# A change to a kernel

A Trainium2 kernel in raw Bass. Each change is traced through the code before it is run; then its result is given, and at the end why.

## The inputs

The reference program's inputs, by name, type and shape:

~~~text
x: float32 [2, 512, 512]
ctx_1024: float32 [2, 1024, 256]
mask_BxS2_bf1: bool [2, 1024]
L0_attn_Wq: float32 [512, 2048]
L0_attn_Wk: float32 [512, 2048]
L0_attn_Wv: float32 [512, 2048]
L0_attn_Wo: float32 [2048, 512]
L0_xattn_Wq: float32 [512, 2048]
L0_xattn_Wk: float32 [256, 2048]
L0_xattn_Wv: float32 [256, 2048]
L0_xattn_Wo: float32 [2048, 512]
L0_xattn_gq: float32 [128]
L0_xattn_gk: float32 [128]
L0_ffn_gate_up_proj: float32 [4, 512, 1024]
L0_ffn_down_proj: float32 [4, 512, 512]
L1_attn_W_K: float32 [16, 128, 512]
L1_attn_W_Q: float32 [16, 128, 512]
L1_attn_W_V: float32 [16, 128, 512]
L1_attn_W_O: float32 [512, 2048]
L1_xattn_Wq: float32 [512, 2048]
L1_xattn_Wk: float32 [256, 1024]
L1_xattn_Wv: float32 [256, 1024]
L1_xattn_Wo: float32 [2048, 512]
L1_ffn_w_gate: float32 [1408, 512]
L1_ffn_w_up: float32 [1408, 512]
L1_ffn_w_down: float32 [512, 1408]
L1_ffn_up_reorder_index: int32 [512]
L1_ffn_down_reorder_index: int32 [1408]
~~~

## The kernel

This version passes the check below. Parts that the changes do not touch are left out, as marked.

~~~python
import numpy as np
import concourse.bass as bass
from concourse import mybir
from contextlib import ExitStack
F32, BF16, U8, I32 = mybir.dt.float32, mybir.dt.bfloat16, mybir.dt.uint8, mybir.dt.int32
ALU = mybir.AluOpType
ACT = mybir.ActivationFunctionType
AX = mybir.AxisListType
B, S, D, H, HD, SC, DC = 2, 512, 512, 16, 128, 1024, 256
P = 128
TOK = B * S
UNITS = B * H
QT = S // P
NT = TOK // P
XC, CC = D // P, DC // P
NEG = -1.0e30
EPS = 1e-5
ISQ = float(1.0 / np.sqrt(HD))
CREDIT = 8
class Layer:
    def __init__(self, name, kv, chunks, causal=False, rope=False, rms=False, gqa=False, masked=False):
        self.name, self.kv, self.chunks = name, kv, chunks
        self.causal, self.rope, self.rms, self.gqa, self.masked = causal, rope, rms, gqa, masked
        self.halves = kv // 512
        self.kt = kv // P
    def head(self, n):
        return 2 * (n // 4) + (n % 2 if self.gqa else n % 4 // 2)
    def batch(self, n):
        return n % 4 // 2 if self.gqa else n % 2
    def kvslot(self, n):
        return n // 2 % 2 if self.gqa else n % 2
    def new_kv(self, n):
        return not self.gqa or n % 2 == 0
    def jobs(self, n, qt):
        proj, pv = -1 <= n < UNITS - 1, n >= 1
        kv = self.new_kv(n + 1)
        if self.rms:
            plan = [[("K", 0)], [("KN", 0), ("K", 1)], [("KN", 1), ("Q", 0), ("PV", 0)], [("QN", 0), ("V", 0), ("V", 1)]]
        elif self.halves == 2:
            plan = [[("K", 0)], [("K", 1)], [("Q", 0), ("PV", 0)], [("V", 0), ("V", 1)]]
            if not kv:
                plan = [[("Q", 0)], [], [("PV", 0)], []]
        else:
            plan = [[("Q", 0)], [("K", 0)], [("PV", 0)], [("V", 0)]]
        return [j for j in plan[qt] if (pv if j[0] == "PV" else proj)]
    def job_list(self, n):
        return [j for qt in range(QT) for j in self.jobs(n, qt)]
    def before(self, n, qt=0, kinds=("K", "KN", "Q", "QN", "PV", "V")):
        return (sum(j[0] in kinds for m in range(-1, n) for j in self.job_list(m))
                + sum(j[0] in kinds for q in range(qt) for j in self.jobs(n, q)))
LAYERS = [Layer("self0", S, XC, causal=True, rope=True), Layer("cross0", SC, CC, rms=True),
          Layer("self1", S, XC, causal=True), Layer("cross1", SC, CC, gqa=True, masked=True)]
FFN_I, E = 512, 4
FI = 1408
IT = FI // P
STAGES = ["self0", "cross0", "ffn0", "self1", "cross1", "ffn1"]
FP8_MAX = 448.0
BY_ACT = ("K", "Q", "PV", "V")
def build(nc, a, out):
    ctx = ExitStack()
    with ctx:
        def sb(name, shape, dt, where=ctx):
            return where.enter_context(nc.sbuf_tensor(name, shape, dt))
        sem = lambda name: ctx.enter_context(nc.semaphore(name))
        xf = sb("xf", [P, NT, D], F32)
        xT = [sb(f"xT_{s}", [P, XC, TOK], BF16) for s in ("hi", "lo")]
        cT = [sb(f"cT_{s}", [P, CC, B * SC], BF16) for s in ("hi", "lo")]
        oT = [sb(f"oT_{s}", [P, H, TOK], BF16) for s in ("hi", "lo")]
        raw_q = sb("raw_q", [P, 2, 512], F32)
        raw_kv = sb("raw_kv", [P, 2, 1024], F32)
        wq = [sb(f"wq_{s}", [P, 2, XC, HD], BF16) for s in ("hi", "lo")]
        wkv = [sb(f"wkv_{s}", [P, 2, 2 * XC * HD], BF16) for s in ("hi", "lo")]
# ... lines 73 to 82 left out
        ps = ctx.enter_context(nc.psum_tensor("ps", [P, 8, 512], F32))
        S_BANK, T_BANK, M_BANK = 0, 4, 6
        w_in = [sem("w_in0"), sem("w_in1")]
        x_in, const_in, const_ok = sem("x_in"), sem("const_in"), sem("const_ok")
        w_split = sem("w_split")
        pool_seq, dve_seq = sem("pool_seq"), sem("dve_seq")
        job_mm, job_hi, job_lo = sem("job_mm"), sem("job_hi"), sem("job_lo")
# ... lines 90 to 93 left out
        y_mm, y_add, ln_var, ln_rstd, ln_x = sem("y_mm"), sem("y_add"), sem("ln_var"), sem("ln_rstd"), sem("ln_x")
# ... lines 95 to 99 left out
        gu_mm, silu_ok, prod_ok, inter_hi, inter_lo = (sem(x) for x in ("gu_mm", "silu_ok", "prod_ok", "inter_hi", "inter_lo"))
        idx_in, row_in0, row_in1, rowd_in, row_y, q_m, q_w, q_ok, q_mm, q_T, diag_ok, diag_mm, diag_cp = (
            sem(x) for x in ("idx_in", "row_in0", "row_in1", "rowd_in", "row_y", "q_m", "q_w", "q_ok", "q_mm", "q_T", "diag_ok", "diag_mm", "diag_cp"))
        fg_mm, fu_mm, g_ok, u_ok, fs_ok, fy_ok = (sem(x) for x in ("fg_mm", "fu_mm", "g_ok", "u_ok", "fs_ok", "fy_ok"))
        idb_ok = sem("idb_ok")
        row_in = [row_in0, row_in1]
        by_name = {L.name: L for L in LAYERS}
        names = STAGES
        stages = [by_name.get(n) for n in names]
        ledger, c = [], dict(job=0, hi=0, lo=CREDIT, sq=0, nrm=0, rope=0, s=0, x=0, split=0, win0=0, win1=0, ln=0, seq=0)
        for L in stages:
# ... lines 111 to 131 left out
        def units(engine, unit):
            unit(0, None)
            with engine.Fori(0, 7) as it:
                for i in range(4):
                    unit(1 + i, it)
            for n in range(UNITS - 3, UNITS):
                unit(n, None)
        def at(f, n, it):
            return f(n) if it is None else it * (f(n + 4) - f(n)) + f(n)
        scope = []
        mem = []
        for li, L in enumerate(stages):
# ... lines 144 to 154 left out
            if names[li] == "ffn1":
                m["idx"] = sb("idx", [P, IT], I32, s)
                m["row"] = sb("row", [P, 2, FI], F32, s)
                m["M"] = sb("M", [P, 2, FI], F32, s)
                m["Q"] = sb("Q", [P, 2, FI], BF16, s)
                m["SG"] = sb("SG", [P, FI], F32, s)
                m["U"] = sb("U", [P, FI], F32, s)
                m["sB"] = sb("sB", [P, 2 * FI + D], F32, s)
                m["diag"] = sb("diag", [P, 2, P], F32, s)
                m["mx"] = sb("mxq", [P, 64], F32, s)
# ... lines 165 to 192 left out
                m["gg"] = sb("gg", [P, 1], F32, s)
            if L.masked:
                m["m8"] = sb("m8", [P, B, SC], U8, s)
                m["mb"] = sb("mb", [P, B, SC], BF16, s)
# ... lines 197 to 199 left out
        def tiles(name):
            if name == "ffn0":
                return [(4 * b + e, 4 + 2 * (e % 2) + b) for e in range(E) for b in range(B)]
            if name == "ffn1":
                return [(t, 7) for t in range(NT)]
            return [(t, t) for t in range(NT)]
        WJ = [("g", t) for t in range(IT)] + [("u", t) for t in range(IT)] + [("d", t) for t in range(D // P)]
        QJ = WJ + [("x", 0)]
        for t in range(NT):
            QJ += ([("x", t + 1)] if t + 1 < NT else []) + [("t", t)]
        QN = {j: k for k, j in enumerate(QJ)}
        width = lambda kind: FI if kind in ("d", "t") else D
        CH = [(0, 512), (512, 1024), (1024, FI)]
        block = ctx.enter_context(nc.Block())
        @block.sync
        def _(sp):
            sp.dma_start(xf[:, :, :], a["x"].rearrange("b (p e) d -> p b e d", e=4)).then_inc(x_in, 16)
            for li, L in enumerate(stages):
                if names[li] == "ffn0":
                    m = mem[li]
                    sp.wait_ge(ln_x, NT * li)
                    for e in range(E):
                        if e:
                            sp.wait_ge(gu_lo, e)
# ... lines 224 to 228 left out
                if names[li] == "ffn1":
                    m = mem[li]
                    sp.wait_ge(ln_x, NT * li)
                    sp.dma_start(m["idx"][:, :], a["didx"]).then_inc(idx_in, 16)
                    for t in range(D // P):
# ... lines 234 to 239 left out
                if L.rope:
                    sp.dma_start(mem[li]["cos"][:, :], a["cos"]).then_inc(const_in, 16)
                    sp.dma_start(mem[li]["sin"][:, :], a["sin"]).then_inc(const_in, 16)
                if L.name == "cross0":
                    for k in range(4):
                        sp.wait_ge(w_split, base - 4 + k - 1)
                        sp.dma_start(raw_kv[:, k % 2, :], a["ctxT"][:, k, :]).then_inc(w_in[k % 2], 16)
                    sp.wait_ge(ln_x, NT * li)
                    sp.dma_start(mem[li]["g"][:, :], a["gqk"]).then_inc(const_in, 16)
                if L.masked:
                    sp.wait_ge(ln_x, NT * li)
                    sp.dma_start(mem[li]["m8"][:, :, :], a["mask"].partition_broadcast(P)).then_inc(const_in, 16)
                cols = 2 * L.chunks * HD
                def qkv(g, j, free):
                    if free is not None:
                        sp.wait_ge(w_split, free)
                    sp.dma_start(raw_q[:, j, :], a["wq" + L.name][bass.ds(2 * g + j, 1), :, :].rearrange("o p n -> p (o n)")).then_inc(w_in[j], 16)
                    if not L.gqa:
                        sp.dma_start(raw_kv[:, j, 0:cols], a["wkv" + L.name][bass.ds(2 * g + j, 1), :, :].rearrange("o p n -> p (o n)")).then_inc(w_in[j], 16)
                    elif j == 0:
                        sp.dma_start(raw_kv[:, j, 0:cols], a["wkv" + L.name][bass.ds(g, 1), :, :].rearrange("o p n -> p (o n)")).then_inc(w_in[j], 16)
                for j in range(2):
                    qkv(0, j, None if li == 0 else base + j - 1)
                with sp.Fori(1, H // 2) as g:
                    for j in range(2):
                        qkv(g, j, g * 2 + (base + j - 1))
                with sp.Fori(0, H // 2) as g:
                    for j in range(2):
                        sp.wait_ge(w_split, g * 2 + (base + H + j - 1))
                        sp.dma_start(raw_q[:, j, :], a["wo" + L.name][bass.ds(2 * g + j, 1), :, :].rearrange("o p n -> p (o n)")).then_inc(w_in[j], 16)
            sp.wait_ge(ln_x, NT * len(stages))
            sp.dma_start(out.rearrange("b (p e) d -> p b e d", e=4), xf[:, :, :]).then_inc(out_ok, 16)
            sp.wait_ge(out_ok, 16)
        @block.gpsimd
        def _(pool):
            nseq = [0]
            def own(ins):
                nseq[0] += 1
                ins.then_inc(pool_seq, 1)
                pool.wait_ge(pool_seq, nseq[0])
            own(nc.gpsimd.memset(ident[:, :], 0.0))
            nc.gpsimd.affine_select(out=ident[:, :], in_=ident[:, :], compare_op=ALU.not_equal, fill=1.0,
                                    base=0, pattern=[[-1, P]], channel_multiplier=1).then_inc(const_ok, 1)
            own(nc.gpsimd.memset(causal_bias[:, :], 0.0))
            nc.gpsimd.affine_select(out=causal_bias[:, :], in_=causal_bias[:, :], compare_op=ALU.is_ge, fill=NEG,
                                    base=384, pattern=[[-1, 512]], channel_multiplier=1).then_inc(const_ok, 1)
            nc.gpsimd.memset(half_neg[:, :], -0.5).then_inc(const_ok, 1)
            nc.gpsimd.memset(ones[:, :], 1.0).then_inc(const_ok, 1)
            pool.wait_ge(const_ok, 4)
            def split_item(pairs, waits, item):
                for s, v in waits:
                    pool.wait_ge(s, v)
                pool.nop(nofuse=True)
                for dst, src in pairs:
                    last = nc.gpsimd.tensor_scalar(dst[0], src, 1.0, 1.0, ALU.mult, ALU.mult)
                last.then_inc(w_hi, 1)
                pool.wait_ge(w_hi, item)
                for dst, src in pairs:
                    last = nc.gpsimd.tensor_tensor(dst[1], src, dst[0], ALU.subtract)
                last.then_inc(w_split, 1)
            for li, L in enumerate(stages):
                c, m = ledger[li], mem[li]
                def inv_std(k):
                    t = tiles(names[li])[k][0]
                    pool.wait_ge(ln_var, c["ln"] + k + 1)
                    own(nc.gpsimd.tensor_scalar(rstd[:, t:t + 1], mv[:, t, 1:2], EPS, None, ALU.add))
                    nc.gpsimd.tensor_tensor(rstd[:, t:t + 1], rstd[:, t:t + 1], half_neg[:, 0:1], ALU.pow).then_inc(ln_rstd, 1)
                if names[li] == "ffn0":
                    def gu_low(e):
                        pool.wait_ge(gu_hi, e + 1)
                        nc.gpsimd.tensor_tensor(m["gu"][1][:, e % 2, :, :], m["raw_gu"][:, :, :], m["gu"][0][:, e % 2, :, :], ALU.subtract).then_inc(gu_lo, 1)
                    gu_low(0)
                    gu_low(1)
                    for e in range(E + 1):
                        if e:
                            inv_std(2 * e - 2)
                            inv_std(2 * e - 1)
                        if e + 2 < E:
                            gu_low(e + 2)
                    continue
                if names[li] == "ffn1":
                    pool.wait_ge(idx_in, 16)
                    nc.gpsimd.tensor_scalar(m["idb"][:, :], ident[:, :], 1.0, 1.0, ALU.mult, ALU.mult).then_inc(idb_ok, 1)
                    def gather(k):
                        kind, t = QJ[k]
                        nc.gpsimd.indirect_dma_start(out=m["row"][:, k % 2, 0:D], out_offset=None, in_=a["wgate" if kind == "g" else "wup"],
                                                     in_offset=bass.IndirectOffsetOnAxis(ap=m["idx"][:, t:t + 1].bitcast(mybir.dt.uint32), axis=0)).then_inc(row_in[k % 2], 16)
                    gather(0)
                    gather(1)
                    for k, (kind, t) in enumerate(QJ):
                        w = width(kind)
                        y, M = m["row"][:, k % 2, 0:w], m["M"][:, k % 2, 0:w]
                        pool.wait_ge(q_m, k + 1)
                        nc.gpsimd.tensor_tensor(y, y, M, ALU.add).then_inc(q_w, 1)
                        if k >= 2:
                            pool.wait_ge(q_mm, k - 1)
                        pool.wait_ge(q_w, k + 1)
                        nc.gpsimd.tensor_tensor(m["Q"][:, k % 2, 0:w], y, M, ALU.subtract).then_inc(q_ok, 1)
                        if k + 2 < 2 * IT:
                            pool.wait_ge(q_ok, k + 1)
                            gather(k + 2)
                        if kind == "t" and t:
                            inv_std(t - 1)
                    inv_std(NT - 1)
                    continue
                cols = 2 * L.chunks * HD
                pT = m["pT"]
                if L.name == "cross0":
                    for k in range(4):
                        half, chunk = k // 2, k % 2
                        sl = slice(half * SC, (half + 1) * SC)
                        split_item([((cT[0][:, chunk, sl], cT[1][:, chunk, sl]), raw_kv[:, k % 2, :])],
                                   [(w_in[k % 2], c[f"win{k % 2}"] - 32 + 16 * (k // 2 + 1))], c["split"] - 4 + k + 1)
                    pool.wait_ge(const_in, 48)
                    nc.gpsimd.tensor_tensor(m["gg"][:, :], m["g"][:, 0:1], m["g"][:, 1:2], ALU.mult).then_inc(const_ok, 1)
                if L.masked:
                    pool.wait_ge(const_in, 64)
                    nc.gpsimd.tensor_scalar(m["mb"][:, :, :], m["m8"][:, :, :], -NEG, NEG, ALU.mult, ALU.add).then_inc(const_ok, 1)
                def split_qkv(j, value, used, item):
                    pairs = [((wq[0][:, j, :, :].rearrange("p c d -> p (c d)"), wq[1][:, j, :, :].rearrange("p c d -> p (c d)")), raw_q[:, j, :])]
                    if not L.gqa or j == 0:
                        pairs.append(((wkv[0][:, j, 0:cols], wkv[1][:, j, 0:cols]), raw_kv[:, j, 0:cols]))
                    split_item(pairs, [(w_in[j], value)] + ([(job_mm, used)] if used is not None else []), item)
                for j in range(2):
                    split_qkv(j, c[f"win{j}"] + (32 if j == 0 or not L.gqa else 16), c["job"] if li else None, c["split"] + j + 1)
                def query_norms(n, it, qt, jobs):
                    for x, (kind, _) in enumerate(jobs):
                        if kind == "QN":
                            pool.wait_ge(job_lo, at(lambda n: c["lo"] + L.before(n, qt) + x + 1, n, it))
                            r = m["nq"][:, (n + 1) % 2, :]
                            nc.gpsimd.tensor_tensor(r, r, half_neg[:, 0:QT], ALU.pow).then_inc(q_norm, 1)
                def rope(n, it, qt, jobs):
                    for x, (kind, _) in enumerate(jobs):
                        if kind not in ("K", "Q"):
                            continue
                        r = ("Q", "K").index(kind)
                        hi = lambda n: c["hi"] + L.before(n, qt, BY_ACT) + x + 1
                        lo = lambda n: c["lo"] + L.before(n, qt) + x + 1
                        pool.wait_ge(job_hi, at(hi, n, it))
                        nc.gpsimd.tensor_tensor(m["swap"][:, r, :], m["swap"][:, r, :], m["sin"][:, :], ALU.mult).then_inc(rope_mul, 1)
                        pool.wait_ge(rope_mul, at(lambda n: c["rope"] + 2 * (n + 1) + r + 1, n, it))
                        pool.wait_ge(job_lo, at(lo, n, it))
                        nc.gpsimd.tensor_tensor(m["rot"][:, r, :], m["rot"][:, r, :], m["swap"][:, r, :], ALU.add).then_inc(rope_sum, 1)
                def unit(n, it):
                    if n % 4 >= 2 and n // 4 < H // 2 - 1:
# ... lines 385 to 388 left out
                    for qt in range(QT):
                        w = P * (qt + 1) if L.causal else L.kv
                        s = lambda n: c["s"] + QT * n + qt + 1
                        pool.wait_ge(r_inv, at(s, n, it))
                        pool.nop(nofuse=True)
                        nc.gpsimd.tensor_scalar(m["p"][:, qt % 2, 0:w], m["p"][:, qt % 2, 0:w], ri[:, qt % 2:qt % 2 + 1], 1.0,
                                                ALU.mult, ALU.mult).then_inc(p_norm, 1)
                        if L.rope:
                            rope(n, it, qt, L.jobs(n, qt))
# ... lines 398 to 405 left out
                for slot in range(2):
                    n_pv = c["job"] + (L.before(UNITS) if slot == 0 else L.before(UNITS + 1))
                    pool.wait_ge(job_mm, n_pv)
                    for k in range(8):
                        h, j = 8 * slot + k, k % 2
                        win = c[f"win{j}"] + 16 * (H // 2) * (1 if L.gqa and j == 1 else 2) + 16 * (h // 2 + 1)
                        split_item([((pT[0][:, slot, k, :], pT[1][:, slot, k, :]), raw_q[:, j, :])], [(w_in[j], win)], c["split"] + H + h + 1)
                for t in range(NT):
                    inv_std(t)
        @block.scalar
        def _(act):
            def x_part(n, t, bank):
                act.wait_ge(x_mm, n + 1)
                b, e = t // 4, t % 4
                nc.scalar.activation(xT[0][:, :, b * S + e:(b + 1) * S:4], ps[:, bank, :].rearrange("p (c n) -> p c n", c=XC), ACT.Copy).then_inc(x_hi, 1)
            for t in range(NT):
                x_part(t, t, t)
            for li, L in enumerate(stages):
                c, m = ledger[li], mem[li]
                if names[li] == "ffn0":
                    def weights_hi(e):
                        if e >= 2:
                            act.wait_ge(y_mm, c["ln"] + 2 * (e - 1))
                        act.wait_ge(gu_in, 16 * (e + 1))
                        nc.scalar.activation(m["gu"][0][:, e % 2, :, :], m["raw_gu"][:, :, :], ACT.Copy).then_inc(gu_hi, 1)
                        act.wait_ge(d_in, 16 * (e + 1))
                        nc.scalar.activation(m["d"][0][:, e % 2, :, :], m["raw_d"][:, :, :], ACT.Copy).then_inc(d_hi, 1)
                    weights_hi(0)
                    weights_hi(1)
                    for e in range(E + 2):
                        if e < E:
                            for i in range(4):
                                act.wait_ge(gu_mm, 4 * e + i + 1)
                                if e:
                                    act.wait_ge(prod_ok, 4 * (e - 1) + i + 1)
                                nc.scalar.activation(m["sg"][:, i, :], ps[:, i, 0:TOK // E], ACT.Silu).then_inc(silu_ok, 1)
                            act.wait_ge(prod_ok, 4 * (e + 1))
                            nc.scalar.activation(m["in"][0][:, e % 2, :, :], m["pr"][:, :, :], ACT.Copy).then_inc(inter_hi, 1)
# ... lines 444 to 449 left out
                if names[li] == "ffn1":
                    for k, (kind, t) in enumerate(QJ):
                        if kind == "t":
                            act.wait_ge(g_ok, t + 1)
                            sx = m["sc"][:, QN[("x", t)]:QN[("x", t)] + 1]
                            nc.scalar.activation(m["SG"][:, :], m["SG"][:, :], ACT.Silu, scale=sx).then_inc(fs_ok, 1)
                        act.wait_ge(q_mm, k + 1)
                        lo = ps[:, 6, :].bitcast(BF16).rearrange("p (c n) -> p c n", n=P)
# ... lines 458 to 505 left out
                def key_norms(n, it, qt, jobs):
                    for x, (kind, half) in enumerate(jobs):
                        if (kind, half) == ("KN", 1):
                            act.wait_ge(job_lo, at(lambda n: c["lo"] + L.before(n, qt) + x + 1, n, it))
                            r = m["rk"][:, (n + 1) % 2, :]
                            nc.scalar.activation(r, r, ACT.Ln).then_inc(k_log, 1)
                            act.wait_ge(k_log, at(lambda n: n + 2, n, it))
                            nc.scalar.activation(r, r, ACT.Exp, scale=-0.5).then_inc(k_norm, 1)
                def rotated(n, it, qt, jobs):
                    for kind, _ in jobs:
                        if kind in ("K", "Q"):
                            r = ("Q", "K").index(kind)
                            act.wait_ge(rope_sum, at(lambda n: c["rope"] + 2 * (n + 1) + r + 1, n, it))
                            nc.scalar.activation(m[kind.lower()][0][:, (n + 1) % 2, :], m["rot"][:, r, :], ACT.Copy).then_inc(rope_hi, 1)
                def turned(n, it, qt):
                    for half in range(L.halves):
                        blocks = qt + 1 if L.causal else 4
                        idx = lambda n: c["x"] + (QT * n + qt) * L.halves + half
                        act.wait_ge(t_mm, at(lambda n: idx(n) + 1, n, it))
                        bank = ps[:, T_BANK + idx(n) % 2, 0:blocks * P].rearrange("p (k q) -> p k q", q=P)
                        nc.scalar.activation(m["pT"][0][:, n % 2, 4 * half:4 * half + blocks, qt * P:qt * P + P], bank, ACT.Copy).then_inc(t_hi, 1)
# ... lines 527 to 558 left out
        def _(dve):
            nseq = [0]
            def own(ins):
                nseq[0] += 1
                ins.then_inc(dve_seq, 1)
                dve.wait_ge(dve_seq, nseq[0])
# ... lines 565 to 567 left out
            def x_part(n, t, bank):
                dve.wait_ge(x_hi, n + 1)
                b, e = t // 4, t % 4
                sl = slice(b * S + e, (b + 1) * S, 4)
                nc.vector.tensor_tensor(xT[1][:, :, sl], ps[:, bank, :].rearrange("p (c n) -> p c n", c=XC), xT[0][:, :, sl], ALU.subtract).then_inc(x_lo, 1)
            for t in range(NT):
                x_part(t, t, t)
            for li, L in enumerate(stages):
# ... lines 576 to 590 left out
                def normalise(k):
                    t = tiles(names[li])[k][0]
                    dve.wait_ge(ln_rstd, c["ln"] + k + 1)
                    dve.wait_ge(ln_var, c["ln"] + k + 1)
                    nc.vector.tensor_scalar(xf[:, t, :], xf[:, t, :], mv[:, t, 0:1], rstd[:, t:t + 1], ALU.subtract, ALU.mult).then_inc(ln_x, 1)
                if names[li] == "ffn0":
                    def down_low(e):
                        dve.wait_ge(d_hi, e + 1)
                        nc.vector.tensor_tensor(m["d"][1][:, e % 2, :, :], m["raw_d"][:, :, :], m["d"][0][:, e % 2, :, :], ALU.subtract).then_inc(d_lo, 1)
                    down_low(0)
                    down_low(1)
                    for e in range(E + 2):
                        if e < E:
                            for i in range(4):
                                dve.wait_ge(silu_ok, 4 * e + i + 1)
                                if e:
                                    dve.wait_ge(inter_hi, e)
                                    dve.wait_ge(inter_lo, e)
                                nc.vector.tensor_tensor(m["pr"][:, i, :], ps[:, i, TOK // E:2 * TOK // E], m["sg"][:, i, :], ALU.mult).then_inc(prod_ok, 1)
                            dve.wait_ge(inter_hi, e + 1)
                            nc.vector.tensor_tensor(m["in"][1][:, e % 2, :, :], m["pr"][:, :, :], m["in"][0][:, e % 2, :, :], ALU.subtract).then_inc(inter_lo, 1)
# ... lines 612 to 622 left out
                if names[li] == "ffn1":
                    for k, (kind, t) in enumerate(QJ):
# ... lines 625 to 632 left out
                        elif kind == "t":
                            if t == 0:
                                dve.wait_ge(diag_cp, len(WJ))
                            dve.wait_ge(fg_mm, t + 1)
                            if t:
                                dve.wait_ge(row_y, 2 * t)
                            nc.vector.tensor_tensor(m["SG"][:, :], ps[:, 0:3, :].rearrange("p a n -> p (a n)")[:, 0:FI], m["sB"][:, 0:FI], ALU.mult).then_inc(g_ok, 1)
                            dve.wait_ge(fu_mm, t + 1)
                            nc.vector.tensor_tensor(m["U"][:, :], ps[:, 3:6, :].rearrange("p a n -> p (a n)")[:, 0:FI], m["sB"][:, FI:2 * FI], ALU.mult).then_inc(u_ok, 1)
                            dve.wait_ge(fs_ok, t + 1)
                            dve.wait_ge(u_ok, t + 1)
                            sx = m["sc"][:, QN[("x", t)]:QN[("x", t)] + 1]
                            nc.vector.scalar_tensor_tensor(out=y, in0=m["U"][:, :], scalar=sx, in1=m["SG"][:, :], op0=ALU.mult, op1=ALU.mult).then_inc(row_y, 2)
                            dve.wait_ge(row_y, 2 * t + 2)
                        src = xf[:, t, :] if kind == "x" else y
                        own(nc.vector.tensor_reduce(m["mx"][:, col], src, AX.X, ALU.max, apply_absolute_value=True))
                        nc.vector.tensor_scalar(m["sc"][:, col], m["mx"][:, col], 1.0 / FP8_MAX, None, ALU.mult)
                        own(nc.vector.reciprocal(m["r"][:, col], m["mx"][:, col]))
                        own(nc.vector.tensor_scalar(y, src, m["r"][:, col], FP8_MAX, ALU.mult, ALU.mult))
                        own(nc.vector.tensor_scalar(M.bitcast(I32), y.bitcast(I32), 0x7F800000, None, ALU.bitwise_and))
                        nc.vector.tensor_scalar(M, M, 2.0 ** -6, 1.5 * 2.0 ** 20, ALU.max, ALU.mult).then_inc(q_m, 1)
                        if kind in "gud":
                            if k >= 2:
                                dve.wait_ge(diag_mm, k - 1)
                            nc.vector.tensor_scalar(m["diag"][:, k % 2, :], ident[:, :], m["sc"][:, col], None, ALU.mult).then_inc(diag_ok, 1)
                        if kind == "t" and t:
                            residual(t - 1)
# ... lines 660 to 663 left out
                def job_parts(n, it, qt, jobs):
                    u = n + 1
                    for x, (kind, half) in enumerate(jobs):
# ... lines 667 to 670 left out
                        else:
                            dve.wait_ge(job_mm, at(lambda n: c["job"] + L.before(n, qt) + x + 1, n, it))
                        if kind == "PV":
                            h = at(L.head, n - 1, it)
# ... lines 675 to 677 left out
                            if L.masked:
                                nc.vector.scalar_tensor_tensor(out=o, in0=src, scalar=m["any"][:, pb:pb + 1], in1=hi, op0=ALU.mult, op1=ALU.subtract).then_inc(job_lo, 1)
                            else:
                                nc.vector.tensor_tensor(o, src, hi, ALU.subtract).then_inc(job_lo, 1)
# ... lines 682 to 696 left out
                                nc.vector.scalar_tensor_tensor(out=o, in0=bank, scalar=m["gg"][:, 0:1], in1=hi, op0=ALU.mult, op1=ALU.subtract).then_inc(job_lo, 1)
                            else:
                                nc.vector.tensor_tensor(o, bank, hi, ALU.subtract).then_inc(job_lo, 1)
                def rotated(n, it, qt, jobs):
                    for kind, _ in jobs:
                        if kind in ("K", "Q"):
                            r = ("Q", "K").index(kind)
                            dve.wait_ge(rope_hi, at(lambda n: c["rope"] + 2 * (n + 1) + r + 1, n, it))
                            o, hi = (m[kind.lower()][k][:, (n + 1) % 2, :] for k in (1, 0))
                            nc.vector.tensor_tensor(o, m["rot"][:, r, :], hi, ALU.subtract).then_inc(rope_lo, 1)
                def turned(n, it, qt):
                    for half in range(L.halves):
                        blocks = qt + 1 if L.causal else 4
                        idx = lambda n: c["x"] + (QT * n + qt) * L.halves + half
                        dve.wait_ge(t_hi, at(lambda n: idx(n) + 1, n, it))
                        bank = ps[:, T_BANK + idx(n) % 2, 0:blocks * P].rearrange("p (k q) -> p k q", q=P)
                        o, hi = (m["pT"][k][:, n % 2, 4 * half:4 * half + blocks, qt * P:qt * P + P] for k in (1, 0))
                        nc.vector.tensor_tensor(o, bank, hi, ALU.subtract).then_inc(t_lo, 1)
# ... lines 715 to 723 left out
                        ins = nc.vector.tensor_tensor_reduce(in1=m["mb"][:, L.batch(n), :], scale=-ISQ, op0=ALU.add, **kw)
# ... lines 725 to 734 left out
                def unit(n, it):
                    for qt in range(QT):
                        scores(n, it, qt)
                        dve.wait_ge(p_exp, at(lambda n: c["s"] + QT * n + qt + 1, n, it))
                        nc.vector.reciprocal(ri[:, qt % 2:qt % 2 + 1], rs[:, qt % 2:qt % 2 + 1]).then_inc(r_inv, 1)
                        job_parts(n, it, qt, L.jobs(n, qt))
                        if L.rope and qt > 0:
                            rotated(n, it, qt - 1, L.jobs(n, qt - 1))
                        if qt > 0:
                            turned(n, it, qt - 1)
                        elif n > 0:
                            turned(n - 1, it, QT - 1)
# ... lines 747 to 771 left out
        def _(pe):
            def three(o, l, r, first, last):
                nc.tensor.matmul(o, l(0), r(0), start=first, stop=False)
                nc.tensor.matmul(o, l(0), r(1), start=False, stop=False)
                return nc.tensor.matmul(o, l(1), r(0), start=False, stop=last)
            def turn_x(t, bank):
                for ch in range(XC):
                    last = nc.tensor.transpose(ps[:, bank, ch * P:ch * P + P], xf[:, t, ch * P:ch * P + P], ident[:, :])
                last.then_inc(x_mm, 1)
# ... lines 781 to 784 left out
            for li, L in enumerate(stages):
                c, m = ledger[li], mem[li]
                if names[li] == "ffn0":
                    pe.wait_ge(x_lo, c["ln"] + NT)
                    n = TOK // E
                    for e in range(E + 2):
# ... lines 791 to 801 left out
                        if e >= 2:
                            for k in (2 * e - 4, 2 * e - 3):
                                pe.wait_ge(ln_x, c["ln"] + k + 1)
                                turn_x(*tiles("ffn0")[k])
                        if 1 <= e <= E:
# ... lines 807 to 816 left out
                if names[li] == "ffn1":
                    def turn_q(k):
                        kind, t = QJ[k]
                        pe.wait_ge(q_ok, k + 1)
                        if k:
                            pe.wait_ge(q_T, k)
                        if kind == "t" and t:
                            pe.wait_ge(fy_ok, t)
                        for blk in range(width(kind) // P):
                            bank = ps[:, 6 + blk // 8, :].bitcast(BF16)
                            last = nc.tensor.transpose(bank[:, blk % 8 * P:blk % 8 * P + P], m["Q"][:, k % 2, blk * P:blk * P + P], m["idb"][:, :])
                        last.then_inc(q_mm, 1)
                        if kind in "gud":
                            pe.wait_ge(diag_ok, k + 1)
                            if k:
                                pe.wait_ge(diag_cp, k)
                            nc.tensor.matmul(ps[:, 5, 0:P], ones[:, :], m["diag"][:, k % 2, :], start=True, stop=True).then_inc(diag_mm, 1)
                    pe.wait_ge(idb_ok, 1)
                    pe.wait_ge(x_lo, c["ln"] + NT)
                    for k in range(len(WJ) + 1):
                        turn_q(k)
                    pe.wait_ge(diag_cp, len(WJ))
                    for t in range(NT):
                        pe.wait_ge(q_T, QN[("x", t)] + 1)
                        if t:
                            pe.wait_ge(u_ok, t)
                        for part, done in ((0, fg_mm), (1, fu_mm)):
                            for n, (lo, hi) in enumerate(CH):
                                for ch in range(XC):
                                    last = nc.tensor.matmul(ps[:, 3 * part + n, 0:hi - lo], m["qxT"][:, t % 2, ch, :], m["wT"][:, part * XC + ch, lo:hi], start=ch == 0, stop=ch == XC - 1)
                            last.then_inc(done, 1)
                        if t + 1 < NT:
                            turn_q(QN[("x", t + 1)])
                        turn_q(QN[("t", t)])
                        pe.wait_ge(q_T, QN[("t", t)] + 1)
                        for i in range(IT):
                            last = nc.tensor.matmul(ps[:, 7, :], m["qtT"][:, t % 2, i, :], m["wdT"][:, i, :], start=i == 0, stop=i == IT - 1)
                        last.then_inc(y_mm, 1)
                    continue
                src = xT if L.chunks == XC else cT
                def job(n, it, qt, x, kind, half):
                    b, u = L.batch(n + 1), n + 1
                    bank = ps[:, M_BANK + (L.before(n, qt) + x) % 2, :]
                    pe.wait_ge(job_lo, at(lambda n: c["lo"] + L.before(n, qt) + x - 1, n, it))
                    if kind in ("Q", "K", "V"):
                        pe.wait_ge(w_split, at(lambda n: c["split"] + L.head(n + 1) + 1, n, it))
                    j = L.head(u) % 2
                    w = lambda part, seg, ch: wkv[part][:, j if not L.gqa else 0, (seg * L.chunks + ch) * HD:(seg * L.chunks + ch + 1) * HD]
                    span = S if L.chunks == XC else SC
                    if kind == "Q":
                        for ch in range(XC):
                            last = three(bank, lambda k: wq[k][:, j, ch, :], lambda k: xT[k][:, ch, b * S:(b + 1) * S], ch == 0, ch == XC - 1)
                    elif kind == "K":
                        o = b * span + half * 512
                        for ch in range(L.chunks):
                            last = three(bank, lambda k: w(k, 0, ch), lambda k: src[k][:, ch, o:o + 512], ch == 0, ch == L.chunks - 1)
                    elif kind == "V":
                        for t in range(4):
                            o = b * span + half * 512 + t * P
                            for ch in range(L.chunks):
                                last = three(bank[:, t * P:t * P + P], lambda k: src[k][:, ch, o:o + P], lambda k: w(k, 1, ch), ch == 0, ch == L.chunks - 1)
                    elif kind == "KN":
                        pe.wait_ge(sq_ok, at(lambda n: c["sq"] + 3 * (n + 1) + half + 1, n, it))
                        last = nc.tensor.matmul(bank, ones[:, :], m["sq"][:, :], start=True, stop=True)
                    elif kind == "QN":
                        pe.wait_ge(sq_ok, at(lambda n: c["sq"] + 3 * (n + 1) + 3, n, it))
                        for q in range(QT):
                            last = nc.tensor.matmul(bank[:, q:q + 1], m["sq"][:, q * P:q * P + P], ones[:, 0:1], start=True, stop=True)
                    else:
                        v, pT = L.kvslot(n - 1), (n - 1) % 2
                        pe.wait_ge(t_lo, at(lambda n: CREDIT + c["x"] + QT * n * L.halves, n, it))
                        for kt in range(L.kt):
                            q0 = kt * P if L.causal else 0
                            last = three(bank[:, q0:S], lambda k: m["v"][k][:, v, kt, :], lambda k: m["pT"][k][:, pT, kt, q0:S], kt == 0, kt == L.kt - 1)
                    last.then_inc(job_mm, 1)
                def turn(n, it, qt):
                    pe.wait_ge(p_norm, at(lambda n: c["s"] + QT * n + qt + 1, n, it))
                    for half in range(L.halves):
                        idx = lambda n: c["x"] + (QT * n + qt) * L.halves + half
                        pe.wait_ge(t_lo, at(lambda n: CREDIT + idx(n) - 1, n, it))
                        for k in range(qt + 1 if L.causal else 4):
                            kk = (4 * half + k) * P
                            last = nc.tensor.transpose(ps[:, T_BANK + idx(n) % 2, k * P:k * P + P], m["p"][:, qt % 2, kk:kk + P], ident[:, :])
                        last.then_inc(t_mm, 1)
# ... lines 901 to 928 left out
                def project(t, h, first, last):
                    b, e = t // 4, t % 4
                    cols = slice(b * S + e, (b + 1) * S, 4)
                    return three(ps[:, t, :], lambda k: oT[k][:, h, cols], lambda k: m["pT"][k][:, h // 8, h % 8, :], first, last)
# ... lines 933 to 945 left out
def kernel(**inputs):
# ... lines 947 to 950 left out
    def heads(w, chunks, perm=None):
        w = _np.asarray(w).reshape(chunks, P, -1, HD)
        if perm is not None:
            w = w[..., perm]
        return w.transpose(2, 1, 0, 3)
    def kv(k, v):
        k = _np.concatenate([k, v], axis=2)
        return k.reshape(k.shape[0], P, -1)
# ... lines 959 to 989 left out
    args = {k[3:]: nc.dram_tensor(k, v.shape, _mybir.dt.from_np(v.dtype), kind="ExternalInput").ap() for k, v in arrays.items()}
    o = nc.dram_tensor("out_0", (B, S, D), _mybir.dt.float32, kind="ExternalOutput").ap()
# ... lines 992 to 995 left out
~~~

## The check

Each version is built for the chip and then run in the instruction-level simulator with its race detector on. The run must end, and the outputs must be finite and agree with the reference within bounds. A version can fail by a data race, a semaphore race, a deadlock, NaN or inf, wrong values, a read of memory that it has not written, or a refusal by the build. The simulator fills memory that was never written with NaN and refuses most reads of bytes that still belong to an earlier tile. The race detector takes semaphore waits and drains, with what follows from them, as order. Queue order serves between TensorE's matmuls and transposes, except in the row-tile case below; on another engine it does not order a compute instruction's write after an earlier compute instruction's read, whatever the distance. It also counts as data races, when nothing orders them, two engines on one PSUM bank and 32-partition quadrant, reads included; two matmuls from different row tiles of one tiling mode into one bank and quadrant; and two Pool instructions in which different Q7 cores both read or both write the same 16 partitions, the cores being counted from each operand's start partition. A wait on an engine's compute instruction covers its earlier compute instructions. Most reads of SBUF or PSUM bytes last written under another tensor's name are refused, padding included.

## Change 1, to the kernel above

~~~diff
--- before.py
+++ after.py
@@ -100,7 +100,7 @@
         gu_mm, silu_ok, prod_ok, inter_hi, inter_lo = (sem(x) for x in ("gu_mm", "silu_ok", "prod_ok", "inter_hi", "inter_lo"))
         idx_in, row_in0, row_in1, rowd_in, row_y, q_m, q_w, q_ok, q_mm, q_T, diag_ok, diag_mm, diag_cp = (
             sem(x) for x in ("idx_in", "row_in0", "row_in1", "rowd_in", "row_y", "q_m", "q_w", "q_ok", "q_mm", "q_T", "diag_ok", "diag_mm", "diag_cp"))
-        fg_mm, fu_mm, g_ok, u_ok, fs_ok, fy_ok = (sem(x) for x in ("fg_mm", "fu_mm", "g_ok", "u_ok", "fs_ok", "fy_ok"))
+        fg_mm, fu_mm, g_ok, gs_ok, fs_ok, fy_ok = (sem(x) for x in ("fg_mm", "fu_mm", "g_ok", "gs_ok", "fs_ok", "fy_ok"))
         idb_ok = sem("idb_ok")
         row_in = [row_in0, row_in1]
         by_name = {L.name: L for L in LAYERS}
@@ -158,7 +158,6 @@
                 m["M"] = sb("M", [P, 2, FI], F32, s)
                 m["Q"] = sb("Q", [P, 2, FI], BF16, s)
                 m["SG"] = sb("SG", [P, FI], F32, s)
-                m["U"] = sb("U", [P, FI], F32, s)
                 m["sB"] = sb("sB", [P, 2 * FI + D], F32, s)
                 m["diag"] = sb("diag", [P, 2, P], F32, s)
                 m["mx"] = sb("mxq", [P, 64], F32, s)
@@ -217,7 +216,7 @@
             for li, L in enumerate(stages):
                 if names[li] == "ffn0":
                     m = mem[li]
-                    sp.wait_ge(ln_x, NT * li)
+                    sp.wait_ge(job_mm, ledger[li]["job"])
                     for e in range(E):
                         if e:
                             sp.wait_ge(gu_lo, e)
@@ -244,11 +243,6 @@
                     for k in range(4):
                         sp.wait_ge(w_split, base - 4 + k - 1)
                         sp.dma_start(raw_kv[:, k % 2, :], a["ctxT"][:, k, :]).then_inc(w_in[k % 2], 16)
-                    sp.wait_ge(ln_x, NT * li)
-                    sp.dma_start(mem[li]["g"][:, :], a["gqk"]).then_inc(const_in, 16)
-                if L.masked:
-                    sp.wait_ge(ln_x, NT * li)
-                    sp.dma_start(mem[li]["m8"][:, :, :], a["mask"].partition_broadcast(P)).then_inc(const_in, 16)
                 cols = 2 * L.chunks * HD
                 def qkv(g, j, free):
                     if free is not None:
@@ -260,6 +254,12 @@
                         sp.dma_start(raw_kv[:, j, 0:cols], a["wkv" + L.name][bass.ds(g, 1), :, :].rearrange("o p n -> p (o n)")).then_inc(w_in[j], 16)
                 for j in range(2):
                     qkv(0, j, None if li == 0 else base + j - 1)
+                if L.rms:
+                    sp.wait_ge(ln_x, NT * li)
+                    sp.dma_start(mem[li]["g"][:, :], a["gqk"]).then_inc(const_in, 16)
+                if L.masked:
+                    sp.wait_ge(ln_x, NT * li)
+                    sp.dma_start(mem[li]["m8"][:, :, :], a["mask"].partition_broadcast(P)).then_inc(const_in, 16)
                 with sp.Fori(1, H // 2) as g:
                     for j in range(2):
                         qkv(g, j, g * 2 + (base + j - 1))
@@ -297,6 +297,26 @@
                 for dst, src in pairs:
                     last = nc.gpsimd.tensor_tensor(dst[1], src, dst[0], ALU.subtract)
                 last.then_inc(w_split, 1)
+            def qkv_splitter(li):
+                L = stages[li]
+                cols = 2 * L.chunks * HD
+                def split_qkv(j, value, used, item):
+                    pairs = [((wq[0][:, j, :, :].rearrange("p c d -> p (c d)"), wq[1][:, j, :, :].rearrange("p c d -> p (c d)")), raw_q[:, j, :])]
+                    if not L.gqa or j == 0:
+                        pairs.append(((wkv[0][:, j, 0:cols], wkv[1][:, j, 0:cols]), raw_kv[:, j, 0:cols]))
+                    split_item(pairs, [(w_in[j], value)] + ([(job_mm, used)] if used is not None else []), item)
+                return split_qkv
+            def start_layer(li):
+                L, c, m = stages[li], ledger[li], mem[li]
+                if L.name == "cross0":
+                    for k in range(4):
+                        half, chunk = k // 2, k % 2
+                        sl = slice(half * SC, (half + 1) * SC)
+                        split_item([((cT[0][:, chunk, sl], cT[1][:, chunk, sl]), raw_kv[:, k % 2, :])],
+                                   [(w_in[k % 2], c[f"win{k % 2}"] - 32 + 16 * (k // 2 + 1))], c["split"] - 4 + k + 1)
+                split_qkv = qkv_splitter(li)
+                for j in range(2):
+                    split_qkv(j, c[f"win{j}"] + (32 if j == 0 or not L.gqa else 16), c["job"] if li else None, c["split"] + j + 1)
             for li, L in enumerate(stages):
                 c, m = ledger[li], mem[li]
                 def inv_std(k):
@@ -304,6 +324,12 @@
                     pool.wait_ge(ln_var, c["ln"] + k + 1)
                     own(nc.gpsimd.tensor_scalar(rstd[:, t:t + 1], mv[:, t, 1:2], EPS, None, ALU.add))
                     nc.gpsimd.tensor_tensor(rstd[:, t:t + 1], rstd[:, t:t + 1], half_neg[:, 0:1], ALU.pow).then_inc(ln_rstd, 1)
+                if L is not None and L.rms:
+                    pool.wait_ge(const_in, 48)
+                    nc.gpsimd.tensor_tensor(m["gg"][:, :], m["g"][:, 0:1], m["g"][:, 1:2], ALU.mult).then_inc(const_ok, 1)
+                if L is not None and L.masked:
+                    pool.wait_ge(const_in, 64)
+                    nc.gpsimd.tensor_scalar(m["mb"][:, :, :], m["m8"][:, :, :], -NEG, NEG, ALU.mult, ALU.add).then_inc(const_ok, 1)
                 if names[li] == "ffn0":
                     def gu_low(e):
                         pool.wait_ge(gu_hi, e + 1)
@@ -311,6 +337,8 @@
                     gu_low(0)
                     gu_low(1)
                     for e in range(E + 1):
+                        if e == E:
+                            start_layer(li + 1)
                         if e:
                             inv_std(2 * e - 2)
                             inv_std(2 * e - 1)
@@ -329,6 +357,9 @@
                     for k, (kind, t) in enumerate(QJ):
                         w = width(kind)
                         y, M = m["row"][:, k % 2, 0:w], m["M"][:, k % 2, 0:w]
+                        if kind == "t":
+                            pool.wait_ge(fs_ok, t + 1)
+                            nc.gpsimd.tensor_tensor(m["SG"][:, :], m["SG"][:, :], m["sB"][:, FI:2 * FI], ALU.mult).then_inc(gs_ok, 1)
                         pool.wait_ge(q_m, k + 1)
                         nc.gpsimd.tensor_tensor(y, y, M, ALU.add).then_inc(q_w, 1)
                         if k >= 2:
@@ -344,24 +375,9 @@
                     continue
                 cols = 2 * L.chunks * HD
                 pT = m["pT"]
-                if L.name == "cross0":
-                    for k in range(4):
-                        half, chunk = k // 2, k % 2
-                        sl = slice(half * SC, (half + 1) * SC)
-                        split_item([((cT[0][:, chunk, sl], cT[1][:, chunk, sl]), raw_kv[:, k % 2, :])],
-                                   [(w_in[k % 2], c[f"win{k % 2}"] - 32 + 16 * (k // 2 + 1))], c["split"] - 4 + k + 1)
-                    pool.wait_ge(const_in, 48)
-                    nc.gpsimd.tensor_tensor(m["gg"][:, :], m["g"][:, 0:1], m["g"][:, 1:2], ALU.mult).then_inc(const_ok, 1)
-                if L.masked:
-                    pool.wait_ge(const_in, 64)
-                    nc.gpsimd.tensor_scalar(m["mb"][:, :, :], m["m8"][:, :, :], -NEG, NEG, ALU.mult, ALU.add).then_inc(const_ok, 1)
-                def split_qkv(j, value, used, item):
-                    pairs = [((wq[0][:, j, :, :].rearrange("p c d -> p (c d)"), wq[1][:, j, :, :].rearrange("p c d -> p (c d)")), raw_q[:, j, :])]
-                    if not L.gqa or j == 0:
-                        pairs.append(((wkv[0][:, j, 0:cols], wkv[1][:, j, 0:cols]), raw_kv[:, j, 0:cols]))
-                    split_item(pairs, [(w_in[j], value)] + ([(job_mm, used)] if used is not None else []), item)
-                for j in range(2):
-                    split_qkv(j, c[f"win{j}"] + (32 if j == 0 or not L.gqa else 16), c["job"] if li else None, c["split"] + j + 1)
+                if not li:
+                    start_layer(li)
+                split_qkv = qkv_splitter(li)
                 def query_norms(n, it, qt, jobs):
                     for x, (kind, _) in enumerate(jobs):
                         if kind == "QN":
@@ -410,6 +426,8 @@
                         h, j = 8 * slot + k, k % 2
                         win = c[f"win{j}"] + 16 * (H // 2) * (1 if L.gqa and j == 1 else 2) + 16 * (h // 2 + 1)
                         split_item([((pT[0][:, slot, k, :], pT[1][:, slot, k, :]), raw_q[:, j, :])], [(w_in[j], win)], c["split"] + H + h + 1)
+                if li + 1 < len(stages) and stages[li + 1] is not None:
+                    start_layer(li + 1)
                 for t in range(NT):
                     inv_std(t)
         @block.scalar
@@ -418,10 +436,13 @@
                 act.wait_ge(x_mm, n + 1)
                 b, e = t // 4, t % 4
                 nc.scalar.activation(xT[0][:, :, b * S + e:(b + 1) * S:4], ps[:, bank, :].rearrange("p (c n) -> p c n", c=XC), ACT.Copy).then_inc(x_hi, 1)
+            nc.scalar.preload_act_table_set("natural_log_exp_and_others")
             for t in range(NT):
                 x_part(t, t, t)
             for li, L in enumerate(stages):
                 c, m = ledger[li], mem[li]
+                if L is not None and li:
+                    nc.scalar.preload_act_table_set("natural_log_exp_and_others")
                 if names[li] == "ffn0":
                     def weights_hi(e):
                         if e >= 2:
@@ -635,15 +656,13 @@
                                 dve.wait_ge(diag_cp, len(WJ))
                             dve.wait_ge(fg_mm, t + 1)
                             if t:
-                                dve.wait_ge(row_y, 2 * t)
+                                dve.wait_ge(row_y, t)
                             nc.vector.tensor_tensor(m["SG"][:, :], ps[:, 0:3, :].rearrange("p a n -> p (a n)")[:, 0:FI], m["sB"][:, 0:FI], ALU.mult).then_inc(g_ok, 1)
                             dve.wait_ge(fu_mm, t + 1)
-                            nc.vector.tensor_tensor(m["U"][:, :], ps[:, 3:6, :].rearrange("p a n -> p (a n)")[:, 0:FI], m["sB"][:, FI:2 * FI], ALU.mult).then_inc(u_ok, 1)
-                            dve.wait_ge(fs_ok, t + 1)
-                            dve.wait_ge(u_ok, t + 1)
+                            dve.wait_ge(gs_ok, t + 1)
                             sx = m["sc"][:, QN[("x", t)]:QN[("x", t)] + 1]
-                            nc.vector.scalar_tensor_tensor(out=y, in0=m["U"][:, :], scalar=sx, in1=m["SG"][:, :], op0=ALU.mult, op1=ALU.mult).then_inc(row_y, 2)
-                            dve.wait_ge(row_y, 2 * t + 2)
+                            nc.vector.scalar_tensor_tensor(out=y, in0=ps[:, 3:6, :].rearrange("p a n -> p (a n)")[:, 0:FI], scalar=sx, in1=m["SG"][:, :], op0=ALU.mult, op1=ALU.mult).then_inc(row_y, 1)
+                            dve.wait_ge(row_y, t + 1)
                         src = xf[:, t, :] if kind == "x" else y
                         own(nc.vector.tensor_reduce(m["mx"][:, col], src, AX.X, ALU.max, apply_absolute_value=True))
                         nc.vector.tensor_scalar(m["sc"][:, col], m["mx"][:, col], 1.0 / FP8_MAX, None, ALU.mult)
@@ -833,25 +852,29 @@
                             nc.tensor.matmul(ps[:, 5, 0:P], ones[:, :], m["diag"][:, k % 2, :], start=True, stop=True).then_inc(diag_mm, 1)
                     pe.wait_ge(idb_ok, 1)
                     pe.wait_ge(x_lo, c["ln"] + NT)
-                    for k in range(len(WJ) + 1):
+                    for k in range(len(WJ)):
                         turn_q(k)
                     pe.wait_ge(diag_cp, len(WJ))
-                    for t in range(NT):
+                    def up(t):
+                        turn_q(QN[("x", t)])
                         pe.wait_ge(q_T, QN[("x", t)] + 1)
-                        if t:
-                            pe.wait_ge(u_ok, t)
                         for part, done in ((0, fg_mm), (1, fu_mm)):
+                            if t:
+                                pe.wait_ge(row_y if part else g_ok, t)
                             for n, (lo, hi) in enumerate(CH):
                                 for ch in range(XC):
                                     last = nc.tensor.matmul(ps[:, 3 * part + n, 0:hi - lo], m["qxT"][:, t % 2, ch, :], m["wT"][:, part * XC + ch, lo:hi], start=ch == 0, stop=ch == XC - 1)
                             last.then_inc(done, 1)
-                        if t + 1 < NT:
-                            turn_q(QN[("x", t + 1)])
+                    up(0)
+                    up(1)
+                    for t in range(NT):
                         turn_q(QN[("t", t)])
                         pe.wait_ge(q_T, QN[("t", t)] + 1)
                         for i in range(IT):
                             last = nc.tensor.matmul(ps[:, 7, :], m["qtT"][:, t % 2, i, :], m["wdT"][:, i, :], start=i == 0, stop=i == IT - 1)
                         last.then_inc(y_mm, 1)
+                        if t + 2 < NT:
+                            up(t + 2)
                     continue
                 src = xT if L.chunks == XC else cT
                 def job(n, it, qt, x, kind, half):
~~~

### Trace

**1. The diff, hunk by hunk.**
- Semaphores: `u_ok` goes and `gs_ok` comes. The [P, FI] F32 tensor `U` goes.
- SP, ffn0: the first wait becomes `job_mm >= ledger[li]["job"]` in place of `ln_x`.
- SP: the `g` and `m8` DMAs, with their `ln_x` waits, move behind `qkv(0, 0)` and `qkv(0, 1)`.
- Pool: `qkv_splitter` and `start_layer` carry the ctx splits and the first two qkv splits. They run before the previous stage's last `inv_std` calls, and in ffn0 at `e == E`. The `gg` and `mb` writes stay at the stage start.
- Pool, ffn1: `SG *= sB[:, FI:2*FI]`, after `fs_ok`, increments `gs_ok`.
- ACT: two `preload_act_table_set` calls.
- DVE, ffn1: `scalar_tensor_tensor` reads banks 3 to 5 directly, and `row_y` steps by 1.
- PE, ffn1: `up(t)` runs two tokens ahead and waits on `g_ok` and `row_y`.

**2. SP counts around cross0.** Let T be the splits done when self0 ends, so base = T+4. The ctx loads wait for T-1, T, T+1 and T+2. Load k=2 reuses `raw_kv` slot 0 and waits for T+1, the split of k=0. `qkv(0,0)` waits for T+3, after k=2 was split. `qkv(0,1)` waits for T+4. The last wo splits on `raw_q` slots 0 and 1 are T-1 and T. Each raw slot is therefore free when it is refilled, and the removed `ln_x` wait guarded none of them.

**3. Can Pool and SP block each other?** Pool runs `start_layer(1)` before stage 0's `inv_std`, and `g` needs `ln_x >= 8`, which needs those `inv_std` calls. `start_layer` waits only on `w_in`, `w_hi` and `job_mm`, and SP now issues both qkv loads before its `ln_x` wait. Pool waits `const_in >= 48` only after `inv_std`. No cycle. For cross1, `m8` sits behind `ln_x >= 32` and both qkv loads precede it. The `w_in[1]` amount is 16, matching the gqa branch's single load.

**4. `start_layer(3)` inside ffn0.** At e=4 Pool has issued `gu_low(0..3)` and `inv_std(0..5)`. SP needs `gu_lo >= 3` for its last printed wait; `gu_low(2)` at e=0 supplies that count. SP's remaining ffn0 lines are left out. SP then reaches `qkv(0, j)`, whose `w_split` counts are complete. No visible cycle.

**5. Are `wq` and `wkv` overwritten too early?** The split waits `(job_mm, c["job"])`, the previous layers' complete job count, so every PE job that read them has completed. `li == 0` has no earlier reader. Projection reads `oT` and `pT`, not these. `cT` has no reader before cross0.

**6. Could PE start jobs too soon now that splits finish early?** A cross0 K job writes bank 6 or 7, which the projection and `turn_x` also use. PE's entry wait for attention layers lies in lines left out (901 to 928). In the version before the change, self1's qkv loads had no `ln_x` wait of their own, and its splits did not depend on the last `x_part`; an `x_lo` wait like the printed ones in the ffn branches must order them there. That supports the order without printing it for each layer.

**7. `gg` and `mb`.** Both are scoped tensors. Pool writes them after `const_in` 48 or 64, whose DMA waited for `ln_x` 8 or 32. The previous layer's scoped reads are over. `const_ok` increments keep their order.

**8. The early `raw_gu` load.** `job_mm` at the complete count covers all cross0 PE jobs, the last PV among them, and through the `t_lo` and `p_norm` waits the work on `p`, `k` and `q`. Still live afterwards is `pT`, holding the wo halves that `project` reads. Does `raw_gu` (or `raw_d`) share bytes with `pT`? The allocations and SP lines 224 to 228 are left out; this stays open. Other ffn0 writers: ACT's `weights_hi` sits behind ACT's own cross0 tail in program order, and `gu_low` and `down_low` follow `gu_hi` and `d_hi`. That tail is not printed either.

**9. ffn1 job order.** QJ after the weights is x0, x1, t0, x2, t1, and so on. PE issues `up(0)`: x0; `up(1)`: x1; then t0; `up(2)`: x2; t1. The last is x7 in `up(7)`, called at t=5, then t6 and t7. The order agrees with the `q_T >= k` waits.

**10. Waits for the first trips.** `up(1)` needs `g_ok >= 1`; DVE gives it at t0 after `fg_mm >= 1`. Its second part needs `row_y >= 1`, which needs `fu_mm >= 1` and `gs_ok >= 1`. Pool's `gs_ok` needs `fs_ok >= 1`, given by ACT after finishing x1, whose transposes precede `up(1)`'s matmuls. Middle trip, `up(4)` at t=2: `g_ok >= 4` comes at t3, after x4 was quantised and `fg_mm >= 4` from `up(3)`. DVE's `residual(2)` needs `y_mm >= c["ln"] + 3`, already issued. Last: t7 needs `fg_mm` and `fu_mm` 8 from `up(7)`. It closes.

**11. Data and banks in ffn1.** `SG` passes DVE, ACT, Pool, DVE through `g_ok`, `fs_ok`, `gs_ok`; the next write is behind `row_y >= t` and the earlier `gs_ok`. Pool's `sB` read is behind ACT's `fs_ok`, itself behind `g_ok`, before which DVE waited `diag_cp >= len(WJ)`. Pool's operands are all SBUF. The DVE instruction has one PSUM tensor input, which the Trainium skill's PSUM page permits. PE rewrites banks 0 to 2 only after `g_ok` and 3 to 5 only after `row_y`; those cover DVE's reads. `qxT[t % 2]` is refilled after transposes of x(t+2), issued after `up(t)`'s matmuls. The product has the same factors, reassociated.

**12. `diag_cp` before x0.** PE now waits `diag_cp >= len(WJ)` before transposing x0. The last diag matmul is already issued. If its copy is made within the same k, this holds; the copying line is left out. Other uses of the old `row_y` scale or of `u_ok` could be only in unprinted lines.

**13. Table preload.** The Trainium skill's ScalarE page names a set with both Exp and Ln, and Copy is filler in every set. That page warns that a function missing from the active set gives garbage, but also says the back end loads a set before each activation that needs one, so Silu is covered.

**14. Weighing.** No printed line yields a fault. The riskiest printed access is DVE's direct read of banks 3 to 5, closed by `pe.wait_ge(row_y if part else g_ok, t)`. The leading residual risk is a race between the early `raw_gu` load and `pT`, then a hang from `diag_cp`. The forecast is a pass.

Verdict before the run: it passes the check (chance of passing: 79 in 100).

### Result

The version passed the check.

## Why change 1 passed

A near version deadlocked:

~~~text
DeadlockException: Deadlock detected!
simulate(): machine quiescent with 49 timeline(s) still parked — deadlock:
  core 0 I-130: parked on SemWait { wait: SyncWait { sync_type: semaphore, id: 130, ant_name: Some("ln_x"), wait_mode: sem_ge_imm, wait_value: Some(8), wait_reg: None }, receive_overhead_ns: 0 }
  core 0 I-2461: parked on SemWait { wait: SyncWait { sync_type: semaphore, id: 131, ant_name: Some("x_mm"), wait_mode: sem_ge_imm, wait_value: Some(9), wait_reg: None }, receive_overhead_ns: 8 }
[cut]
~~~

From that version to this one:

~~~diff
--- before.py
+++ after.py
@@ -244,9 +244,4 @@
                         sp.wait_ge(w_split, base - 4 + k - 1)
                         sp.dma_start(raw_kv[:, k % 2, :], a["ctxT"][:, k, :]).then_inc(w_in[k % 2], 16)
-                    sp.wait_ge(ln_x, NT * li)
-                    sp.dma_start(mem[li]["g"][:, :], a["gqk"]).then_inc(const_in, 16)
-                if L.masked:
-                    sp.wait_ge(ln_x, NT * li)
-                    sp.dma_start(mem[li]["m8"][:, :, :], a["mask"].partition_broadcast(P)).then_inc(const_in, 16)
                 cols = 2 * L.chunks * HD
                 def qkv(g, j, free):
@@ -260,4 +255,10 @@
                 for j in range(2):
                     qkv(0, j, None if li == 0 else base + j - 1)
+                if L.rms:
+                    sp.wait_ge(ln_x, NT * li)
+                    sp.dma_start(mem[li]["g"][:, :], a["gqk"]).then_inc(const_in, 16)
+                if L.masked:
+                    sp.wait_ge(ln_x, NT * li)
+                    sp.dma_start(mem[li]["m8"][:, :, :], a["mask"].partition_broadcast(P)).then_inc(const_in, 16)
                 with sp.Fori(1, H // 2) as g:
                     for j in range(2):
~~~

The change makes Pool run `start_layer(li + 1)` before the current stage's `inv_std(t)` calls. This was the easiest place to close a cycle. `start_layer(1)` waits on `w_in` for the first two qkv loads of cross0. Only afterwards does `inv_std` feed `ln_rstd`, which `normalise` needs before it increments `ln_x`.

It holds because `qkv(0, j, None if li == 0 else base + j - 1)` now stands before `sp.wait_ge(ln_x, NT * li)`. The loads depend only on `w_split` counts that Pool's ctx splits supply, so Pool gets through.

In the near version that wait came first. SP held at `ln_x` 8, which is `NT * 1`. Pool held for loads that SP had not issued, so `ln_x` could not reach 8. The message shows a wait on `ln_x` for 8 and one on `x_mm` for 9. The second is likely ACT's `x_part`, waiting for the first `turn_x` after self0. The message names no engines and is cut, so Pool's part is read from the code. The masked layer had the same order with `ln_x` 32; that case was not run, because the first cycle stops the kernel.

The deciding rule comes from the code: each engine's stream waits in program order, so a load that Pool needs must not stand behind a wait that Pool's later work satisfies.

On a chip. No chip run of this version is shown, and a pass in the simulator leaves that open.

The trace in hindsight. Step 3 decided it: it found the possible cycle between Pool and SP and closed it with both qkv loads standing before the `ln_x` wait, which is the order the near version lacked. Its numbers recount: `const_in` 48 and 64, `ln_x` 8 and 32, a `w_in[1]` amount of 16. Steps 4, 6, 8 and 12 rested partly on left-out lines, and step 6 inferred an `x_lo` wait. The clean run settles, for the simulator only, step 8's doubt about `raw_gu` and `pT`, step 6's job entry and step 12's `diag_cp` wait.

To carry over. When one engine's next-layer waits are moved ahead of the work that ends the current layer, check that the queue issuing the awaited loads has no earlier wait on that same ending work.
